# A change to a kernel

A Trainium2 kernel in raw Bass for eight cores. Each change is traced through the code before it is run; then its result is given, and at the end why.

## The inputs

From the reference program:

~~~python
kernel_name = 'mk_sandwich_d1_jaxref_1024_c45f63'
def setup_inputs(seed: int = 0):
    np.random.seed(seed)
    _w = jnp.asarray
    def _L0_attn_setup():
        import jax, jax.numpy as jnp
        import numpy as np
        DIM = 1024
        HEADS = 16
        DIM_HEAD = DIM // HEADS
        key = jax.random.key(seed)
        k_x, k_qkv, k_out_w, k_out_b = jax.random.split(key, 4)
        x = jax.random.normal(k_x, (2, 2048, DIM), dtype=jnp.float32)
        w_qkv = jax.random.normal(k_qkv, (3 * DIM, DIM), dtype=jnp.float32) * (1.0 / np.sqrt(DIM))
        w_out = jax.random.normal(k_out_w, (DIM, DIM), dtype=jnp.float32) * (1.0 / np.sqrt(DIM))
        b_out = jax.random.normal(k_out_b, (DIM,), dtype=jnp.float32) * 0.01
        return {'x': x, 'w_qkv': w_qkv, 'w_out': w_out, 'b_out': b_out}
    _L0_attn_in = _L0_attn_setup()
    def _L0_ffn_setup():
        import jax, jax.numpy as jnp
        import numpy as np
        D_IN, D_HID = (1024, 4096)
        def _ternary(key, shape):
            return jax.random.randint(key, shape, -1, 2).astype(jnp.float32)
        def _tlin(x, w, s):
            return jnp.einsum('bsi,oi->bso', x, w) * s
        key = jax.random.key(seed)
        ks = jax.random.split(key, 12)
        inv = lambda fan: 1.0 / np.sqrt(fan).astype(np.float32)
        return {'x': jax.random.normal(ks[0], (4, 2048, D_IN), dtype=jnp.float32), 'w1_w': _ternary(ks[1], (D_HID, D_IN)), 'w1_s': jax.random.uniform(ks[2], (D_HID,), dtype=jnp.float32) * inv(D_IN), 'w2_w': _ternary(ks[3], (D_HID, D_IN)), 'w2_s': jax.random.uniform(ks[4], (D_HID,), dtype=jnp.float32) * inv(D_IN), 'h1_w': _ternary(ks[5], (D_HID, D_HID)), 'h1_s': jax.random.uniform(ks[6], (D_HID,), dtype=jnp.float32) * inv(D_HID), 'h2_w': _ternary(ks[7], (D_HID, D_HID)), 'h2_s': jax.random.uniform(ks[8], (D_HID,), dtype=jnp.float32) * inv(D_HID), 'w3_w': _ternary(ks[9], (D_IN, D_HID)), 'w3_s': jax.random.uniform(ks[10], (D_IN,), dtype=jnp.float32) * inv(D_HID)}
    _L0_ffn_in = _L0_ffn_setup()
    _d = {
        "L0_attn_x": _L0_attn_in["x"],
        "L0_attn_w_qkv": _L0_attn_in["w_qkv"],
        "L0_attn_w_out": _L0_attn_in["w_out"],
        "L0_attn_b_out": _L0_attn_in["b_out"],
        "L0_ffn_w1_w": _L0_ffn_in["w1_w"],
        "L0_ffn_w1_s": _L0_ffn_in["w1_s"],
        "L0_ffn_w2_w": _L0_ffn_in["w2_w"],
        "L0_ffn_w2_s": _L0_ffn_in["w2_s"],
        "L0_ffn_h1_w": _L0_ffn_in["h1_w"],
        "L0_ffn_h1_s": _L0_ffn_in["h1_s"],
        "L0_ffn_h2_w": _L0_ffn_in["h2_w"],
        "L0_ffn_h2_s": _L0_ffn_in["h2_s"],
        "L0_ffn_w3_w": _L0_ffn_in["w3_w"],
        "L0_ffn_w3_s": _L0_ffn_in["w3_s"],
    }
    _x0 = _d["L0_attn_x"]
    _d["L0_attn_x"] = jax.random.normal(jax.random.fold_in(jax.random.key(seed), 1), (8, 4096, 1024), dtype=_x0.dtype)
    del _x0
    return _d
~~~

## The kernel

This version passes the check below. Parts that the changes do not touch are left out, as marked.

~~~python
import numpy as np
from contextlib import ExitStack
import concourse.bass as bass
import concourse.mybir as mybir
from concourse.bass_utils import run_bass_kernel_spmd
F32 = mybir.dt.float32
BF16 = mybir.dt.bfloat16
AF = mybir.ActivationFunctionType
ALU = mybir.AluOpType
D = 1024
FF = 4096
KD = D // 128
KF = FF // 128
NCORES = 8
EPS = 1e-5
# ... lines 16 to 23 stand in the diff
          [M_H1 + (1880 * i) // (127 - U_W) for i in range(128 - U_W)]
DN_AFTER = 8
E_AFTER = 12
PV_LAST = UNIT_AT[127] + 12
DN_LAST = PV_LAST + 16
OP_T = 61
# ... lines 30 to 35 stand in the diff
    nc = bass.Bass("TRN2", target_bir_lowering=False)
    x_f = nc.dram_tensor("x_f", [D, T], F32, kind="ExternalInput").ap()
    wqkv_s = nc.dram_tensor("wqkv_s", [3 * KD, 128, D], F32, kind="ExternalInput").ap()
    wall_s = nc.dram_tensor("wall_s", [NCH, 128, 4096], F32, kind="ExternalInput").ap()
    bout_s = nc.dram_tensor("bout_s", [128, KD], F32, kind="ExternalInput").ap()
    s1_v = nc.dram_tensor("s1_v", [128, KF], F32, kind="ExternalInput").ap()
    s2_v = nc.dram_tensor("s2_v", [128, KF], F32, kind="ExternalInput").ap()
    h1s_v = nc.dram_tensor("h1s_v", [128, KF], F32, kind="ExternalInput").ap()
    h2s_v = nc.dram_tensor("h2s_v", [128, KF], F32, kind="ExternalInput").ap()
    w3s_v = nc.dram_tensor("w3s_v", [128, KD], F32, kind="ExternalInput").ap()
    out_f = nc.dram_tensor("out_f", [D, T], F32, kind="ExternalOutput").ap()
    q_sc = nc.dram_tensor("q_sc", [KD, 128, T], BF16, kind="Internal").ap()
    ln_sc = nc.dram_tensor("ln_sc", [KD, 128, T], BF16, kind="Internal").ap()
    k_sc = nc.dram_tensor("k_sc", [KD, 128, T], BF16, kind="Internal").ap()
    v_sc = nc.dram_tensor("v_sc", [KD, 128, T], BF16, kind="Internal").ap()
    x1_sc = nc.dram_tensor("x1_sc", [KD, 128, T], F32, kind="Internal").ap()
    wall_b = nc.dram_tensor("wall_b", [NCH, 128, 4096], BF16, kind="Internal").ap()
# ... lines 53 to 61 left out
    with ExitStack() as octx:
        def sem(name):
            return octx.enter_context(nc.semaphore(name))
        def sbuf(ctx, name, cols, dt):
            return ctx.enter_context(nc.sbuf_tensor(name, [128, cols], dt))
        h0_sb = sbuf(octx, "h0_sb", KF * 512, BF16)
        hx_sb = sbuf(octx, "hx_sb", 2 * KD * 512, F32)
        wq_sb = h0_sb[:, 0:8192]
        lnb = [h0_sb[:, 8192 + 4096 * i:8192 + 4096 * (i + 1)] for i in range(2)]
        qt = [hx_sb.bitcast(BF16)[:, 4096 * i:4096 * (i + 1)] for i in range(2)]
        ones = sbuf(octx, "ones", 128, BF16)
        eps = sbuf(octx, "eps", 1, F32)
        bout_sb = sbuf(octx, "bout_sb", KD, F32)
        s1_sb = sbuf(octx, "s1_sb", KF, F32)
        s2_sb = sbuf(octx, "s2_sb", KF, F32)
        h1s_sb = sbuf(octx, "h1s_sb", KF, F32)
        h2s_sb = sbuf(octx, "h2s_sb", KF, F32)
        w3s_sb = sbuf(octx, "w3s_sb", KD, F32)
        psS = [octx.enter_context(nc.psum_tensor(f"psS{i}", [128, 1024], F32)) for i in range(2)]
        psP = octx.enter_context(nc.psum_tensor("psP", [128, 512], F32))
# ... lines 82 to 88 stand in the diff
            sq_sb = sbuf(ctx1, "sq_sb", KD * 512, BF16)
            kt = [sbuf(ctx1, f"kt{i}", KD * 512, BF16) for i in range(2)]
            vt = [sbuf(ctx1, f"vt{i}", KD * 512, BF16) for i in range(2)]
            m_sb = sbuf(ctx1, "m_sb", 512, F32)
            ms_sb = sbuf(ctx1, "ms_sb", 512, F32)
            va_sb = sbuf(ctx1, "va_sb", 512, F32)
            r_sb = sbuf(ctx1, "r_sb", 512, F32)
            tp = [sbuf(ctx1, f"tp{i}", 512, F32) for i in range(2)]
            wv = wkv_sb[:].rearrange("p (oj x) -> p oj x", x=1024)
            a_wq = [sem("a_wq0"), sem("a_wq1"), sem("a_wk"), sem("a_wv")]
            a_x0 = [sem(f"a_x0_{i}") for i in range(4)]
            a_x = [sem("a_x0"), sem("a_x1")]
            a_stq = sem("a_stq")
            a_stl = [sem("a_stl0"), sem("a_stl1")]
            a_stk = [sem("a_stk0"), sem("a_stk1")]
            a_stv = [sem("a_stv0"), sem("a_stv1")]
            a_sq = sem("a_sq")
# ... lines 106 to 110 left out
            a_v = sem("a_v")
# ... lines 112 to 116 left out
            with nc.Block() as block:
                @block.sync
                def _(e):
# ... lines 120 to 130 left out
                    for j in range(NB):
                        if j + 2 < NB:
# ... lines 133 to 139 left out
                        elif j in Q_BLOCKS[2:]:
# ... lines 141 to 146 left out
                                    in_=kt[j % 2][:].rearrange("p (c t) -> p c t", t=512)
                                    ).then_inc(a_stk[j % 2], 16)
                        e.wait_ge(a_ve, 8 * j + 8)
                        e.dma_start(out=v_3d[:, :, col(j)],
                                    in_=vt[j % 2][:].rearrange("p (c t) -> p c t", t=512)
                                    ).then_inc(a_stv[j % 2], 16)
                    e.wait_ge(d_cst, 96)
                    e.wait_ge(a_stq, 16)
                    e.wait_ge(a_stl[0], 32)
                    e.wait_ge(a_stl[1], 48)
                    for s in (*a_stk, *a_stv):
                        e.wait_ge(s, 16 * (NB // 2))
                @block.gpsimd
                def _(e):
                    e.wait_ge(a_x0[2], 16)
                    for oj in range(24):
                        w = wq_sb if oj < 8 else wkv_sb
# ... lines 164 to 169 stand in the diff
                        x_landed(e, j)
                        e.wait_ge(a_st, 2 * j)
                        e.activation(out=sq_sb[:], in_=xt[j % 2][:], func=AF.Square).then_inc(a_sq, 1)
                    def rstd(j):
                        e.wait_ge(a_ln, lnv(j, 4))
                        e.activation(out=va_sb[:], in_=va_sb[:], func=AF.Ln,
                                     bias=eps[:]).then_inc(a_rs, 1)
                        e.wait_ge(a_rs, 2 * j + 1)
                        e.activation(out=r_sb[:], in_=va_sb[:], func=AF.Exp,
                                     scale=-0.5).then_inc(a_rs, 1)
                    e.wait_ge(v_one, 2)
                    for i in range(4):
                        e.wait_ge(a_x0[i], 16)
                        e.activation(out=sq_sb[:, 1024 * i:1024 * (i + 1)],
                                     in_=xt[0][:, 1024 * i:1024 * (i + 1)],
                                     func=AF.Square).then_inc(a_sq, 1)
                    rstd(0)
                    for j in range(NB):
                        if j + 1 < NB:
                            square(j + 1)
                        for oc in range(0 if j == 0 else 8, 16):
# ... lines 191 to 194 left out
                            e.copy(out=(qt if oc < 8 else kt)[j % 2][:, col(oc % 8)],
                                   in_=psF[n % 3][:]).then_inc(a_qc, 1)
                            if oc == 14 and j + 1 < NB:
                                rstd(j + 1)
                        v4 = vt[j % 2][:].rearrange("p (c t d) -> p c t d", t=4, d=128)
                        for i in range(8):
                            t4, g = i // 2, i % 2
                            e.wait_ge(a_v, 8 * j + i + 1)
# ... lines 203 to 207 left out
                def _(e):
                    e.memset(ones[:], 1.0).then_inc(v_one, 1)
                    e.memset(eps[:], EPS).then_inc(v_one, 1)
                    def ln1(j):
# ... lines 212 to 217 left out
                        else:
                            x_landed(e, j)
                            if j >= 2:
                                e.wait_ge(a_v, 8 * (j - 1))
# ... lines 222 to 247 left out
                    for j in range(NB):
                        ln1(j)
                @block.tensor
                def _(e):
# ... lines 252 to 276 left out
                    for j in range(NB):
                        lb = lnb[j % 2]
                        for oc in range(0 if j == 0 else 8, 16):
# ... lines 280 to 282 left out
                            if j == 0 and oc in (0, 2, 8):
                                e.wait_ge(a_wq[(0, 2, 8).index(oc)], (32, 96, 128)[(0, 2, 8).index(oc)])
                            if n >= 3:
                                e.wait_ge(a_qc, n - 2)
                            for k in range(KD):
                                if oc == (0 if j == 0 else 8):
                                    e.wait_ge(a_ln, lnv(j, 6 + 2 * k))
                                m = e.matmul(psF[n % 3][:], w[:, k * 128:(k + 1) * 128],
                                             lb[:, col(k)], start=(k == 0), stop=(k == KD - 1))
                            m.then_inc(a_qk, 1)
                            if oc == 11 and j + 1 < NB:
# ... lines 294 to 296 left out
                        for i in range(8):
# ... lines 298 to 305 left out
                            m.then_inc(a_v, 1)
        with ExitStack() as ctx2:
# ... lines 308 to 324 left out
            mT, vT, rT = (sbuf(ctx2, n, 512, F32) for n in ("mT", "vT", "rT"))
            tT = [sbuf(ctx2, f"tT{i}", 512, F32) for i in range(2)]
            xr_sb = [sbuf(ctx2, f"xr{i}", 512, F32) for i in range(2)]
            cs_sb = [sbuf(ctx2, f"cs{i}", 512, BF16) for i in range(2)]
            qs_sb = [sbuf(ctx2, f"qs{i}", 512, BF16) for i in range(2)]
            e_sb = [e_all[:, i * 1024:(i + 1) * 1024] for i in range(4)]
            acc_sb = [acc_all[:, i * 1024:(i + 1) * 1024] for i in range(2)]
            af_sb = e_all
            sq_sb = acc_all.bitcast(BF16)
            h1o_sb = hx_sb.bitcast(BF16)
            ffn_sb = hx_sb[:, 0:KD * 512]
            x1_sb = hx_sb[:, KD * 512:2 * KD * 512]
            d_w = [sem(f"d_w{i}") for i in range(NS)]
            d_ws = [sem(f"d_ws{i}") for i in range(NS)]
            d_kv = [sem("d_kv0"), sem("d_kv1")]
            d_xr = [sem("d_xr0"), sem("d_xr1")]
            d_x1c = [sem("d_x1c0"), sem("d_x1c1")]
# ... lines 342 to 348 stand in the diff
            p_s = sem("p_s")
            p_pv = sem("p_pv")
            p_dn = sem("p_dn")
            p_op = sem("p_op")
            p_st3 = sem("p_st3")
            p_st2 = sem("p_st2")
            p_stf = sem("p_stf")
            p_f = sem("p_f")
            c_e = sem("c_e")
            c_r = sem("c_r")
            c_af = sem("c_af")
            c_x = sem("c_x")
            c_rs3 = sem("c_rs3")
            c_rs2 = sem("c_rs2")
            c_rsf = sem("c_rsf")
            c_th = sem("c_th")
            c_g = sem("c_g")
            c_cq = sem("c_cq")
            v_sc2 = sem("v_sc2")
            v_acc = sem("v_acc")
            v_pv = sem("v_pv")
            v_o = sem("v_o")
            v_sq = sem("v_sq")
            v_l3 = sem("v_l3")
            v_l2 = sem("v_l2")
            v_lf = sem("v_lf")
            v_w = sem("v_w")
            v_ff = sem("v_ff")
            def chunks(r):
                out = [] if r == 0 else list(range(C_H1 + OP_T))
                out += [C_WO, C_WO + 1] if r < NB else []
                return out + ([] if r == 0 else list(range(C_H1 + OP_T, C_WO)))
            def first(r):
                return 0 if r == 0 else 2 + NCH * (r - 1)
            def place(r, c):
                return first(r) + chunks(r).index(c)
# ... lines 385 to 391 stand in the diff
                @block.gpsimd
                def _(e):
                    def slot_free(r, c):
                        f = 136 * (r - 1)
                        if c >= C_WO:
                            e.wait_ge(p_op, 8 * r + 4 * (c - C_WO + 1))
                        elif c >= C_W3:
                            e.wait_ge(p_f, f + 128 + c - C_W3 + 1)
                        elif c >= C_H1:
                            e.wait_ge(p_f, f + 64 + c - C_H1 + 1)
                        else:
                            e.wait_ge(p_f, f + 4 * (c + 1))
                    order = [(r, c) for r in range(NB + 1) for c in chunks(r)]
                    stores = [0] * NS
                    def kept(i):
                        return order[i][0] == kept_in(order[i][1])
                    def lq_load(i):
                        e.wait_ge(p_q, 8 * (i - 1))
# ... lines 410 to 425 stand in the diff
                            q_store(5)
                            q_store(6)
                        if i >= NS:
# ... lines 429 to 434 stand in the diff
                            landed(e, i - 1)
                            e.dma_start(out=wall_b[order[i - 1][1]], in_=stg[(i - 1) % NS][:]
                                        ).then_inc(d_ws[(i - 1) % NS], 16)
                            stores[(i - 1) % NS] += 1
                @block.sync
                def _(e):
                    def kv_load(g):
                        pc, a = g % 8, g // 8
                        if g >= 2:
# ... lines 444 to 450 stand in the diff
                        e.wait_ge(d_x1s, 16 * (f + 1))
                        for c in range(KD):
                            if 8 * f + c >= 2:
                                fp, cp = divmod(8 * f + c - 2, 8)
                                e.wait_ge(v_lf, 27 * fp + 3 + 3 * (cp + 1))
                            e.dma_start(out=xr_sb[c % 2][:], in_=x1_sc[c][:, col(f)]
                                        ).then_inc(d_x1c[c % 2], 16)
                        e.wait_ge(v_lf, 27 * (f + 1))
                        e.dma_start(out=out_3d[:, :, col(f)],
                                    in_=ffn_sb.rearrange("p (c t) -> p c t", t=512)).then_inc(d_out, 16)
                    kv_load(0)
                    kv_load(1)
                    for r in range(NB + 1):
                        if r >= 2:
                            last_ln(r - 2)
                        if r == NB:
                            break
                        for pc in range(8):
                            if 8 * r + pc + 2 < 8 * NB:
# ... lines 470 to 479 left out
                    last_ln(NB - 1)
                    e.wait_ge(d_out, 16 * NB)
                @block.scalar
                def _(e):
                    def exps(a, u):
                        for i in range(2):
# ... lines 486 to 488 left out
                            if s >= 4:
# ... lines 490 to 494 left out
                                elif tp < 30:
# ... lines 496 to 500 left out
                    def reciprocal(g):
# ... lines 502 to 504 left out
                        e.activation(out=lnr_sb[:], in_=psF[g % 2][:] if g < 8 else psP[:],
# ... lines 506 to 510 left out
                    def rstd(v, out, n, ready, at, done):
                        e.wait_ge(ready, at)
                        e.activation(out=v[:], in_=v[:], func=AF.Ln, bias=eps[:]).then_inc(done, 1)
                        e.wait_ge(done, 2 * n + 1)
                        e.activation(out=out[:], in_=v[:], func=AF.Exp, scale=-0.5).then_inc(done, 1)
                    def tanh(f, oj):
                        n = 32 * f + oj
                        e.wait_ge(p_f, 136 * f + 2 * oj + 1)
                        if n >= 2:
                            e.wait_ge(v_w, 2 * (n - 2) + 1 + (0 if oj >= 2 else 0))
                        e.activation(out=th_sb[oj % 2][:], in_=psF[(2 * oj) % 3][:], func=AF.Tanh,
                                     scale=s1h_sb[:, oj:oj + 1]).then_inc(c_th, 1)
                    def gelu(f, t):
                        out, scale = (h1o_sb, h1s_sb) if t < KF else (h0_sb, h2s_sb)
                        oj = t % KF
                        e.wait_ge(p_f, 136 * f + 64 + t + 1)
                        if t == 0:
# ... lines 528 to 534 stand in the diff
                                     scale=scale[:, oj:oj + 1]).then_inc(c_g, 1)
                    def copy_square(f, oj):
                        e.wait_ge(v_ff, 8 * f + oj + 1)
                        if 8 * f + oj >= 2:
                            e.wait_ge(p_stf, 8 * f + oj - 1)
                        e.copy(out=cs_sb[oj % 2][:], in_=ffn_sb[:, col(oj)]).then_inc(c_cq, 1)
                        e.activation(out=qs_sb[oj % 2][:], in_=ffn_sb[:, col(oj)],
                                     func=AF.Square).then_inc(c_cq, 1)
# ... lines 543 to 549 stand in the diff
                            e.wait_ge(p_op, 8 * a + oc + 1)
                            e.activation(out=af_sb[:, col(oc)], in_=bank[oc % 2], func=AF.Identity,
                                         bias=bout_sb[:, oc:oc + 1]).then_inc(c_af, 1)
                    def x1_square(a, c):
                        e.wait_ge(v_l3, 27 * a + 3 + 3 * (c + 1))
                        if c == 0:
                            e.wait_ge(p_st3, 2 * (a + 1))
                        e.copy(out=ln2_sb[:, col(c)], in_=x1_sb[:, col(c)]).then_inc(c_x, 1)
                        e.activation(out=sq_sb[:, col(c)], in_=x1_sb[:, col(c)],
                                     func=AF.Square).then_inc(c_x, 1)
                    def last_rstd(f):
                        rstd(vT, rT, f, v_lf, 27 * f + 3, c_rsf)
                    e.wait_ge(v_sc2, 2)
                    for r in range(NB + 1):
                        f = r - 1
                        if r == 0:
                            for u in range(128):
                                exps(0, u)
# ... lines 568 to 589 stand in the diff
                        def attend(m):
                            nonlocal u_next
                            if r >= NB:
                                return
                            while u_next < 128 and UNIT_AT[u_next] < m:
                                if u_next % 16 == 1 and u_next > 1:
                                    reciprocal(8 * r + u_next // 16 - 1)
                                exps(r, u_next)
                                u_next += 1
                        if r >= 2:
                            copy_square(f - 1, 7)
                        for oj in range(KF):
                            attend(16 * oj + 8)
                            tanh(f, oj)
                            if oj == 1 and r >= 2:
                                last_rstd(f - 1)
                        for t in range(0, 2 * KF, 2):
# ... lines 607 to 609 left out
                            if t == OP_T - 3 and r < NB:
                                reciprocal(8 * r + 7)
                                outproj(r)
                            if t == OP_T - 1 and r < NB:
                                rstd(vT, rT, r, v_l3, 27 * r + 3, c_rs3)
                        for oj in range(KD - 1):
                            if r < NB:
                                for c in range(3 * oj, min(3 * oj + 3, KD)):
                                    x1_square(r, c)
                            if oj == 3 and r < NB:
                                rstd(vT, rT, r, v_l2, 19 * r + 3, c_rs2)
                            copy_square(f, oj)
                    copy_square(NB - 1, 7)
                    last_rstd(NB - 1)
                @block.vector
                def _(e):
                    def sums(g, tk):
# ... lines 627 to 634 left out
                        elif 2 <= tk < 30:
# ... lines 636 to 647 left out
                    def even_sums(g, tk):
# ... lines 649 to 651 left out
                        if tk == 2:
                            if g >= 2:
                                e.wait_ge(v_acc, acc_at(g - 1))
                            e.tensor_tensor(out=acc, in0=e_sb[(s - 2) % 4], in1=e_sb[s % 4],
                                            op=ALU.add).then_inc(v_acc, 1)
                        elif tk > 2:
                            e.wait_ge(v_acc, acc_at(g) + tk // 2 - 1)
                            e.tensor_tensor(out=acc, in0=acc, in1=e_sb[s % 4],
                                            op=ALU.add).then_inc(v_acc, 1)
                        if tk == 30:
                            e.wait_ge(v_acc, acc_at(g) + 15)
                            if g >= 1:
                                e.wait_ge(p_dn, g)
                            e.tensor_copy(out=hi_sb[:], in_=acc).then_inc(v_acc, 1)
                            e.wait_ge(v_acc, acc_at(g) + 16)
                            e.tensor_tensor(out=lo_sb[:], in0=acc, in1=hi_sb[:],
                                            op=ALU.subtract).then_inc(v_acc, 1)
# ... lines 669 to 675 stand in the diff
                        for i in range(2):
                            sums(8 * a + u // 16, 2 * (u % 16) + i)
                    def product_out(g):
                        e.wait_ge(p_pv, 32 * (g + 1))
                        if g >= 1:
                            e.wait_ge(v_o, g)
                        e.tensor_copy(out=pvc_sb[:], in_=psP[:]).then_inc(v_pv, 1)
                    def normalize(g):
                        e.wait_ge(c_r, 2 * g + 2)
                        e.wait_ge(v_pv, g + 1)
                        if g >= 8 and g % 8 == 0:
                            e.wait_ge(p_op, 8 * (g // 8))
                        e.tensor_tensor(out=o_sb[:, col(g % 8)], in0=pvc_sb[:], in1=rec_sb[:],
                                        op=ALU.mult).then_inc(v_o, 1)
                    def moments(m, v, tmp, sum_ps, sq_ps, done, base, st, st_at):
                        e.wait_ge(st, st_at)
                        e.tensor_scalar(out=m[:], in0=sum_ps, scalar1=1.0 / D,
# ... lines 693 to 733 left out
                    def last_moments(f):
                        e.wait_ge(v_l2, 19 * min(f + 2, NB))
                        if f >= 1:
                            e.wait_ge(v_lf, 27 * f)
                        moments(mT, vT, tT[0], psF[2][:], psP[:], v_lf, 27 * f, p_stf, 8 * (f + 1))
# ... lines 739 to 758 left out
                    def result_out(f, oj):
                        e.wait_ge(p_f, 136 * f + 128 + oj + 1)
                        e.tensor_scalar(out=ffn_sb[:, col(oj)], in0=psF[oj % 2][:],
                                        scalar1=w3s_sb[:, oj:oj + 1], scalar2=None,
                                        op0=ALU.mult).then_inc(v_ff, 1)
                    e.wait_ge(d_cst, 96)
                    e.tensor_scalar(out=s1h_sb[:], in0=s1_sb[:], scalar1=0.5, scalar2=None,
                                    op0=ALU.mult).then_inc(v_sc2, 1)
                    e.wait_ge(v_sc2, 1)
                    e.tensor_tensor(out=s12_sb[:], in0=s1h_sb[:], in1=s2_sb[:],
                                    op=ALU.mult).then_inc(v_sc2, 1)
                    for r in range(NB + 1):
                        f = r - 1
                        if r == 0:
                            for n in range(8):
                                q_out(n)
                            for u in range(128):
                                if u % 16 == 0 and u:
                                    product_out(u // 16 - 1)
# ... lines 778 to 785 stand in the diff
                            ln3_moments(0)
                            for c in range(KD):
                                ln3(0, c)
                            ln2_moments(0)
                            for c in range(KD):
                                ln2(0, c)
                            continue
                        u_next = 0
                        def attend(m):
                            nonlocal u_next
                            if r >= NB:
                                return
                            while u_next < 128 and UNIT_AT[u_next] + E_AFTER <= m:
                                g = 8 * r + u_next // 16 - 1
                                if u_next % 16 == 0 and u_next:
                                    product_out(g)
                                if u_next % 16 == 1 and u_next > 1:
# ... lines 803 to 807 left out
                        for oj in range(KF):
# ... lines 809 to 811 left out
                            e.scalar_tensor_tensor(out=u_sb[oj % 2][:], in0=th_sb[oj % 2][:], scalar=1.0,
                                                   in1=psF[(2 * oj) % 3][:], op0=ALU.add,
# ... lines 814 to 819 left out
                            e.scalar_tensor_tensor(out=h0_sb[:, col(oj)], in0=psF[(2 * oj + 1) % 3][:],
# ... lines 821 to 825 left out
                        if r < NB:
# ... lines 827 to 830 left out
                        for oj in range(KD):
                            if r < NB:
# ... lines 833 to 840 left out
                    last_moments(NB - 1)
                    for c in range(KD):
                        last_ln(NB - 1, c)
                @block.tensor
                def _(e):
# ... lines 846 to 860 left out
                    def products(a, u):
                        for i in range(2):
# ... lines 863 to 878 left out
                            if a == 0 and tk % 2:
                                for hh in range(2):
                                    m = e.matmul(psF[g % 2][hh * 64:(hh + 1) * 64, :], ones[:, 0:64],
                                                 e_sb[s % 4][:, col(hh)], start=(tk == 1), stop=False,
                                                 skip_group_check=True)
                            m.then_inc(p_pv, 1)
                    def row_sums(g):
                        if g >= 8:
                            e.wait_ge(v_pv, g + 1)
                        e.wait_ge(v_acc, acc_at(g + 1))
                        src = (hi_sb[:], lo_sb[:]) if g < 8 else (hi_sb[:], lo_sb[:], e_sb[2], e_sb[3])
                        for i in range(len(src)):
                            for hh in range(2):
                                m = e.matmul((psF[g % 2] if g < 8 else psP)[hh * 64:(hh + 1) * 64, :],
                                             ones[:, 0:64], src[i][:, col(hh)], start=(g >= 8 and i == 0),
                                             stop=(i == len(src) - 1), skip_group_check=True)
                        m.then_inc(p_dn, 1)
                    def q_tile(n, ks=range(KD)):
                        i, oc = divmod(n, 8)
                        if ks[0] == 0:
                            if i >= 2 and oc == 0:
# ... lines 900 to 913 stand in the diff
                                         skip_group_check=True)
                        if ks[-1] == KD - 1:
                            m.then_inc(p_q, 1)
                    def outproj(a):
                        e.wait_ge(v_o, 8 * (a + 1))
                        for oc in range(KD):
                            i = place(a, C_WO + oc // 4)
                            if oc % 4 == 0:
                                landed(e, i)
                            if oc >= 2:
                                e.wait_ge(c_af, 8 * a + oc - 1)
                            w = stg[i % NS][:, (oc % 4) * 1024:(oc % 4 + 1) * 1024]
                            for k in range(KD):
                                m = e.matmul(bank[oc % 2], w[:, k * 128:(k + 1) * 128],
                                             o_sb[:, col(k)], start=(k == 0), stop=(k == KD - 1))
                            m.then_inc(p_op, 1)
# ... lines 930 to 951 left out
                    def last_stats(f, oj):
                        e.wait_ge(c_cq, 16 * f + 2 * (oj + 1))
                        if oj == 0 and f + 1 < NB:
                            e.wait_ge(c_r, 2 * (8 * (f + 1) + 7) + 1)
                        e.matmul(psF[2][:], ones[:], cs_sb[oj % 2][:], start=(oj == 0),
                                 stop=(oj == KD - 1), skip_group_check=True)
                        e.matmul(psP[:], ones[:], qs_sb[oj % 2][:], start=(oj == 0),
                                 stop=(oj == KD - 1), skip_group_check=True).then_inc(p_stf, 1)
                    for r in range(NB + 1):
                        f = r - 1
                        if r == 0:
                            for n in range(8):
                                q_tile(n)
                            for u in range(128):
                                scores(0, u)
                                if u:
# ... lines 968 to 986 stand in the diff
                        sums_next = 0
                        def attend(m):
                            nonlocal u_next, sums_next
                            if r >= NB:
                                return
                            if u_next < 128 and UNIT_AT[u_next] <= m:
                                scores(r, u_next)
                                if u_next:
                                    products(r, u_next - 1)
                                u_next += 1
                            if sums_next < 7 and u_next > 16 * (sums_next + 1) and \
                                    UNIT_AT[16 * (sums_next + 1)] + DN_AFTER <= m:
                                row_sums(8 * r + sums_next)
                                sums_next += 1
                            if m == PV_LAST:
                                products(r, 127)
                            if m == DN_LAST:
                                row_sums(8 * r + 7)
                            if m == OP_AT:
                                outproj(r)
                            if m == ST3_AT:
                                ln3_stats(r)
                        for oj in range(KF):
                            i = place(r, oj // 2)
                            if oj % 2 == 0:
                                landed(e, i)
                            for h in range(2):
                                n = 2 * oj + h
                                w = stg[i % NS][:, (oj % 2) * 2048 + h * 1024:(oj % 2) * 2048 + (h + 1) * 1024]
                                if n >= 3:
                                    e.wait_ge(v_w, 64 * f + n - 2)
# ... lines 1018 to 1028 stand in the diff
                                        e.wait_ge(v_l2, 19 * f + 3 + 2 * (k + 1))
                                    m = e.matmul(psF[n % 3][:], w[:, k * 128:(k + 1) * 128],
                                                 ln2_sb[:, col(k)], start=(k == 0), stop=(k == KD - 1),
                                                 skip_group_check=True)
                                m.then_inc(p_f, 1)
                                if n == 0 and f >= 1:
                                    last_stats(f - 1, 7)
                        for t in range(2 * KF):
                            n = 64 + t
                            i = place(r, C_H1 + t)
                            src = h0_sb if t < KF else h1o_sb
                            attend(M_H1 + 32 * t)
                            landed(e, i)
                            if t < 3:
                                e.wait_ge(v_w, 64 * f + n - 2)
                            else:
                                e.wait_ge(c_g, 64 * f + t - 2)
                            for k in range(KF):
# ... lines 1047 to 1052 left out
                                m = e.matmul(psF[n % 3][:], stg[i % NS][:, k * 128:(k + 1) * 128],
# ... lines 1054 to 1056 left out
                        for oj in range(KD):
# ... lines 1058 to 1063 left out
                            for k in range(KF):
                                if oj == 0:
                                    e.wait_ge(c_g, 64 * f + 32 + k + 1)
                                if oj == 3 and k == 8 and r < NB:
                                    ln2_stats(r)
                                m = e.matmul(psF[oj % 2][:], stg[i % NS][:, k * 128:(k + 1) * 128],
# ... lines 1070 to 1074 left out
                    last_stats(NB - 1, 7)
    return nc
def _stage_weight(w):
    O, I = w.shape
# ... lines 1079 to 1090 left out
def kernel(L0_attn_x, L0_attn_w_qkv, L0_attn_w_out, L0_attn_b_out,
# ... lines 1092 to 1097 left out
    shared = {
        "wqkv_s": _stage_weight(np.asarray(L0_attn_w_qkv, f32)),
        "wall_s": _stage_all(np.asarray(L0_ffn_w1_w, f32), np.asarray(L0_ffn_w2_w, f32),
# ... lines 1101 to 1118 left out
~~~

## The check

Each version is built for the chip and then run in the instruction-level simulator with its race detector on. The run must end, and the outputs must be finite and agree with the reference within bounds. A version can fail by a data race, a semaphore race, a deadlock, NaN or inf, wrong values, a read of memory that it has not written, or a refusal by the build. The simulator fills memory that was never written with NaN and refuses most reads of bytes that still belong to an earlier tile.

## Change 1, to the kernel above

~~~diff
--- before.py
+++ after.py
@@ -16,8 +16,9 @@
 C_W, C_H1, C_H2, C_W3, C_WO = 0, 16, 48, 80, 88
 NCH = 90
 NS = 4
+EARLY = 64
 def kept_in(c):
-    return (0 if c >= 88 else 1) + c % 4
+    return -1 if EARLY <= c < 88 else (0 if c >= 88 else 1) + c % 4
 M_H1, M_H2, M_W3 = 512, 1536, 2560
 U_W = 20
 UNIT_AT = [128 + 19 * u for u in range(U_W)] + \
@@ -30,6 +31,7 @@
 OP_AT = M_H1 + 32 * OP_T
 ST3_AT = OP_AT + 12
 Q_BLOCKS = [6, 7, 1, 2, 3, 4, 5]
+Q_PART = {u: 3 * (u // 4) + u % 4 - 1 for u in range(128) if u % 4}
 def build_program(T):
     NB = T // 512
     TKT = T // 128
@@ -82,7 +84,10 @@
         psF = [octx.enter_context(nc.psum_tensor(f"psF{i}", [128, 512], F32)) for i in range(3)]
         bank = [psS[0][:, 0:512], psS[0][:, 512:1024], psS[1][:, 0:512], psS[1][:, 512:1024]]
         d_cst = sem("d_cst")
+        d_cv = [sem("d_cv0"), sem("d_cv1")]
         v_one = sem("v_one")
+        def convert(e, c):
+            e.dma_start(out=wall_b[c], in_=wall_s[c]).then_inc(d_cv[0 if c < EARLY + 7 else 1], 16)
         with ExitStack() as ctx1:
             wkv_sb = sbuf(ctx1, "wkv_sb", 16 * 1024, BF16)
             xt = [sbuf(ctx1, f"xt{i}", KD * 512, F32) for i in range(2)]
@@ -164,6 +169,9 @@
                         e.dma_start(out=w[:, (oj if oj < 8 else oj - 8) * 1024:
                                           ((oj if oj < 8 else oj - 8) + 1) * 1024],
                                     in_=wqkv_s[oj]).then_inc(a_wq[(oj + 8) // 8 if oj >= 2 else 0], 16)
+                    for j in range(1, NB):
+                        e.wait_ge(a_v, 8 * j)
+                        convert(e, EARLY + j - 1)
                 @block.scalar
                 def _(e):
                     def square(j):
@@ -342,7 +350,7 @@
             d_x1s = sem("d_x1s")
             d_out = sem("d_out")
             d_lq = [sem("d_lq0"), sem("d_lq1")]
-            d_qst = sem("d_qst")
+            d_qst = [sem(f"d_qst{i}") for i in range(len(Q_BLOCKS))]
             p_q = sem("p_q")
             v_q = sem("v_q")
             c_q = sem("c_q")
@@ -385,7 +393,7 @@
             def landed(e, i):
                 e.wait_ge(d_w[i % NS], 16 * (i // NS + 1))
             def q_bank(n):
-                return psF[1 + n % 2] if n < 8 else psF[2] if n < 40 else psF[2 * (n % 2)]
+                return psF[1 + n % 2] if n < 8 else psF[2] if n < 32 else psF[2 * (n % 2)]
             def acc_at(g):
                 return 17 * g if g < 8 else 136 + 31 * (g - 8)
             with nc.Block() as block:
@@ -410,16 +418,18 @@
                         e.dma_start(out=lnb[i % 2].rearrange("p (c t) -> p c t", t=512),
                                     in_=ln_3d[:, :, col(Q_BLOCKS[i])]).then_inc(d_lq[i % 2], 16)
                     def q_store(i):
-                        if i < 5:
+                        if i < 4:
                             e.wait_ge(v_q, 8 * (i + 1))
                         else:
-                            e.wait_ge(c_q, 8 * (i - 4))
+                            e.wait_ge(c_q, 8 * (i - 3))
                         e.dma_start(out=q_3d[:, :, col(Q_BLOCKS[i])],
                                     in_=qt[i % 2].rearrange("p (c t) -> p c t", t=512)
-                                    ).then_inc(d_qst, 16)
+                                    ).then_inc(d_qst[i], 16)
                     for i, (r, c) in enumerate(order):
                         if i == NS:
                             for b in range(5):
+                                for c in range(EARLY + 7 + (17 * b) // 5, EARLY + 7 + (17 * (b + 1)) // 5):
+                                    convert(e, c)
                                 q_store(b)
                                 lq_load(b + 2)
                         if i == NS + 2:
@@ -429,6 +439,9 @@
                             slot_free(*order[i - NS])
                             if kept(i - NS):
                                 e.wait_ge(d_ws[i % NS], 16 * stores[i % NS])
+                        if (r, c) == (1, EARLY):
+                            e.wait_ge(d_cv[0], 16 * 7)
+                            e.wait_ge(d_cv[1], 16 * (88 - EARLY - 7))
                         e.dma_start(out=stg[i % NS][:], in_=wall_s[c] if r <= kept_in(c) else wall_b[c]
                                     ).then_inc(d_w[i % NS], 16)
                         if i >= 1 and kept(i - 1):
@@ -444,7 +457,7 @@
                             e.wait_ge(p_pv, 32 * (g - 1))
                         e.dma_start(out=k_sb[g % 2][:], in_=k_sc[pc]).then_inc(d_kv[g % 2], 16)
                         if pc == 0 and a >= 1:
-                            e.wait_ge(d_qst, 16 * (Q_BLOCKS.index(a) + 1))
+                            e.wait_ge(d_qst[Q_BLOCKS.index(a)], 16)
                         e.dma_start(out=q_sb[g % 2][:], in_=q_sc[pc][:, col(a)]).then_inc(d_kv[g % 2], 16)
                         e.dma_start(out=v_sb[g % 2][:], in_=v_sc[pc]).then_inc(d_kv[g % 2], 16)
                     def last_ln(f):
@@ -528,7 +541,8 @@
                             if f >= 1:
                                 e.wait_ge(d_out, 16 * f)
                             else:
-                                e.wait_ge(d_qst, 16 * len(Q_BLOCKS))
+                                e.wait_ge(d_qst[5], 16)
+                                e.wait_ge(d_qst[6], 16)
                             e.wait_ge(d_x1s, 16 * min(f + 1, NB))
                             e.wait_ge(v_l2, 19 * min(f + 1, NB))
                         e.activation(out=out[:, col(oj)], in_=psF[(64 + t) % 3][:], func=AF.Gelu,
@@ -543,7 +557,7 @@
                     def q_out(n):
                         e.wait_ge(p_q, n + 1)
                         if n % 8 == 0:
-                            e.wait_ge(d_qst, 16 * (n // 8 - 1))
+                            e.wait_ge(d_qst[n // 8 - 2], 16)
                         e.copy(out=qt[n // 8 % 2][:, col(n % 8)], in_=q_bank(n)[:]).then_inc(c_q, 1)
                     def outproj(a):
                         for oc in range(KD):
@@ -568,22 +582,18 @@
                                 if u % 16 == 2 and u > 2:
                                     reciprocal(u // 16 - 1)
                             reciprocal(7)
-                            for n in range(40, 44):
+                            for n in range(32, 37):
                                 q_out(n)
                             outproj(0)
-                            for n in range(44, 48):
+                            for n in range(37, 41):
                                 q_out(n)
                             rstd(vT, rT, 0, v_l3, 3, c_rs3)
-                            for c in range(4):
+                            q_out(41)
+                            for c in range(KD):
                                 x1_square(0, c)
-                            q_out(48)
-                            q_out(49)
-                            for c in range(4, KD):
-                                x1_square(0, c)
-                            q_out(50)
-                            q_out(51)
+                                q_out(42 + c)
                             rstd(vT, rT, 0, v_l2, 3, c_rs2)
-                            for n in range(52, 56):
+                            for n in range(50, 56):
                                 q_out(n)
                             continue
                         u_next = 0
@@ -669,7 +679,7 @@
                     def q_out(n):
                         e.wait_ge(p_q, n + 1)
                         if n % 8 == 0 and n >= 16:
-                            e.wait_ge(d_qst, 16 * (n // 8 - 1))
+                            e.wait_ge(d_qst[n // 8 - 2], 16)
                         e.tensor_copy(out=qt[n // 8 % 2][:, col(n % 8)],
                                       in_=q_bank(n)[:]).then_inc(v_q, 1)
                     def unit(a, u):
@@ -778,8 +788,8 @@
                                 even_sums(u // 16, 2 * (u % 16))
                                 if u % 16 == 3 and u > 3:
                                     normalize(u // 16 - 1)
-                                if u % 4 == 3:
-                                    q_out(8 + u // 4)
+                                if u in Q_PART and Q_PART[u] % 4 == 3:
+                                    q_out(8 + Q_PART[u] // 4)
                             product_out(7)
                             normalize(7)
                             squares(0)
@@ -900,14 +910,14 @@
                                 e.wait_ge(d_lq[i % 2], 16 * (i // 2))
                             if 2 <= n < 8:
                                 e.wait_ge(v_q, n - 1)
-                            elif 8 <= n < 40:
+                            elif 8 <= n < 32:
                                 e.wait_ge(v_q, n)
-                            elif n == 40:
+                            elif n == 32:
                                 e.wait_ge(c_r, 13)
-                            elif n == 41:
-                                e.wait_ge(v_q, 40)
-                            elif n >= 42:
-                                e.wait_ge(c_q, n - 41)
+                            elif n == 33:
+                                e.wait_ge(v_q, 32)
+                            elif n >= 34:
+                                e.wait_ge(c_q, n - 33)
                         for k in ks:
                             m = e.matmul(q_bank(n)[:], wq_sb[:, oc * 1024 + k * 128:oc * 1024 + (k + 1) * 128],
                                          lnb[i % 2][:, col(k)], start=(k == 0), stop=(k == KD - 1),
@@ -968,19 +978,21 @@
                                     products(0, u - 1)
                                 if u % 16 == 1 and u > 1:
                                     row_sums(u // 16 - 1)
-                                q_tile(8 + u // 4, range(2 * (u % 4), 2 * (u % 4) + 2))
+                                if u in Q_PART:
+                                    p = Q_PART[u]
+                                    q_tile(8 + p // 4, range(2 * (p % 4), 2 * (p % 4) + 2))
                             products(0, 127)
                             row_sums(7)
-                            for n in range(40, 44):
+                            for n in range(32, 37):
                                 q_tile(n)
                             outproj(0)
-                            for n in range(44, 48):
+                            for n in range(37, 41):
                                 q_tile(n)
                             ln3_stats(0)
-                            for n in range(48, 52):
+                            for n in range(41, 50):
                                 q_tile(n)
                             ln2_stats(0)
-                            for n in range(52, 56):
+                            for n in range(50, 56):
                                 q_tile(n)
                             continue
                         u_next = 0
@@ -1018,11 +1030,11 @@
                                 elif n < 2 and f >= 1:
                                     e.wait_ge(v_ff, 8 * (f - 1) + 6 + n + 1)
                                 elif n == 0:
-                                    e.wait_ge(c_q, 15)
+                                    e.wait_ge(c_q, 23)
                                 elif f >= 1:
                                     e.wait_ge(v_lf, 27 * (f - 1) + 1)
                                 elif n == 2:
-                                    e.wait_ge(c_q, 16)
+                                    e.wait_ge(c_q, 24)
                                 for k in range(KD):
                                     attend(8 * n + k)
                                     if n == 0:
~~~

### Trace

1. The hunks in order.
- `EARLY = 64`, and `kept_in` returns -1 for 64..87: touches which of `wall_s`/`wall_b` a load reads, and the stores.
- `Q_PART`: indices for the query tiles inside round 0.
- `d_cv` and `convert`: DRAM to DRAM, `wall_s[c]` to `wall_b[c]`.
- Phase 1 gpsimd: seven converts behind `a_v`.
- `d_qst` becomes seven semaphores.
- `q_bank`: boundary 40 becomes 32.
- `q_store`: boundary 5 becomes 4. A new `for c in range(...)` of converts stands at `i == NS`.
- Load loop: waits on `d_cv` at `(1, EARLY)`.
- `kv_load`, `gelu` and both `q_out`: waits on the new `d_qst`.
- Scalar and tensor sequences for tiles 32..55, vector and tensor ones for tiles 8..31; `q_tile` waits; the feed-forward waits 23 and 24.

2. `kept_in`. Chunks 64..87 give -1. `kept(i)` compares a round of at least 0 with -1, so no store is made for them, and `r <= kept_in(c)` is false, so every load reads `wall_b[c]`. Those bytes must come from `convert` alone. Phase 1 runs j = 1..7 and converts 64..70. The second loop runs b = 0..4 with bounds 71+0, 71+3, 71+6, 71+10, 71+13, 71+17, which covers 71..87. All 24 chunks are written once. `d_cv[0]` takes c < 71, seven converts; `d_cv[1]` takes seventeen, and 88-64-7 = 17. Both totals match the waits. Each wait asks for the full sum, so no partial count can meet it. The cast runs on gpsimd, which is where the Trainium skill's DMA page requires a cast to be issued.

3. Are the reads of `wall_b[64..87]` behind the wait? `chunks(1)` is 0..76, then 88, 89, then 77..87. Chunk 64 is the first of the converted ones in that list, and the guard `if (r, c) == (1, EARLY)` stands before its load. By that list the later ones follow on the same issuing engine. This holds only if `c` in the load is the chunk of `order[i]`, which needs a check in the loop body.

4. The loop body, by hand. The outer loop is `for i, (r, c) in enumerate(order):`. Inside it, at `i == NS`, stands `for c in range(EARLY + 7 + (17 * b) // 5, ...): convert(e, c)`. This is a plain Python for statement in the same function, so it rebinds the outer `c`. 
- `order[0]` = (0, 88), `order[1]` = (0, 89), `order[2]` = (1, 0), `order[3]` = (1, 1), `order[4]` = (1, 2).
- At i = 4 = NS, `c` enters as 2. After b = 0 it is 73; after b = 4, whose range is 84..87, it is 87. `q_store` and `lq_load` take their own arguments and do not restore it.
- Then `slot_free(*order[0])` uses `order`, not `c`, so it waits `p_op` at 4 as intended.
- `(1, 87) == (1, 64)` is false, so no `d_cv` wait is issued.
- The load is `wall_s[c] if r <= kept_in(c) else wall_b[c]` with c = 87: `kept_in(87)` = -1, so slot 0 receives `wall_b[87]` instead of `wall_s[2]`.
At i = 5 the enumerate rebinds `c` to 3 and the loop is right again.

5. Is that load of `wall_b[87]` ordered after the convert that writes it? `convert(e, 87)` was issued by gpsimd in b = 4 and increments only `d_cv[1]`. Between it and the load gpsimd waits on `c_q` at 8 inside `q_store(4)`, on `p_q` at 40 inside `lq_load(6)`, and on `p_op` at 4. None of these is a consequence of the convert, and no other engine waits on `d_cv` in the printed lines. Its only wait comes at (1, 64), many loads later. The Trainium skill's DMA page says that two DMAs on one queue are not ordered and that a reader must wait on the writer's completion semaphore. A write of DRAM `wall_b[87]` and a read of it stand unordered. It may well have landed in time by luck, but nothing orders the pair.

6. What follows if it did land: `landed` at place(1, 2) = 4 still counts 16, so nothing stalls. For r = 1, oj = 4 and 5 multiply `ln2_sb` by a `w3` chunk in place of the `w1`/`w2` chunk. Columns 4 and 5 of `h0_sb` for token block 0 are wrong, which spreads through both hidden layers. The output would be finite and wrong for 512 tokens of each core.

7. The remaining places. `Q_PART`: u = 1, 2, 3 give 0, 1, 2; u = 5 gives 3; u = 127 gives 95. Tiles 8..31 take four parts each, and `q_out` fires on part 3. Tile 8 waits `v_q` 8, tile 31 waits 31; all use `psF[2]`, one after another.

8. Tile 32 uses `psF[0]` and waits `c_r` 13, the first reciprocal increment of group 6, the last even group. Tile 33 uses `psF[2]` and waits `v_q` 32. Tile 34 waits `c_q` 1, the copy of tile 32; tile 55 waits 22, tile 53's copy. The banks alternate correctly. Feed-forward n = 0 takes `psF[0]`, last used by tile 54, whose copy is `c_q` 23; n = 2 takes `psF[2]` after tile 55, 24. Both match.

9. Stores: i = 3 waits `v_q` 32, i = 4 waits `c_q` 8 (tiles 32..39), i = 6 waits 24. Buffer reuse: `q_out(16)` waits `d_qst[0]`, `q_out(32)` waits `d_qst[2]`, `q_out(48)` waits `d_qst[4]`. `gelu` waits stores 5 and 6, and scalar has already waited 2, 3 and 4; 0 and 1 precede through vector's waits before its later copies. `kv_load` waits the store of its own block.

10. Can the new sequence stall? Tile 48 needs `lq_load(6)`, issued after `c_q` 8 and `p_q` 40; tensor reaches tiles 39 and 40 first, since `outproj(0)` needs only chunks at i = 0 and 1. Scalar's `q_out(37..40)` and `q_out(42 + c)` follow the tensor order 37..40, `ln3_stats`, 41..49. No cycle appears. The bodies of `ln3_stats` and `ln2_stats` are left out.

11. Weighing. One Python name decides the result: the inner `c` makes load 4 read `wall_b[87]`. That read is unordered with its convert on every schedule, so a race detector would be expected to stop there before outputs are compared. The wrong weights of step 6 come second, certain too but seen only at the comparison. The forecast is a data race in DRAM, with wrong values as the alternative should the detector treat the pair as ordered.

Verdict before the run: it fails with a data race (chance of passing: 3 in 100).

### Result

The version failed with a data race.

~~~text
RaceCondition: Single-core race (core 0)
READ(wall_b) without proper synchronization with prior op WRITE(wall_b) that updates d_cv1 to 272, but this READ only waited on d_cv1 >= 160. Both are SDMA packets (numbered per (queue, engine) ring, over the whole run, in the order their producers registered them): prior is packets on SWDGE queue 0 (qPoolDynamic) engines 0,1,2,3,4,5,6,7,8,9,10,11,12,13,14,15 (#61 on engine 0); current is packets on SWDGE queue 0 (qPoolDynamic) engines 0,1,2,3,4,5,6,7,8,9,10,11,12,13,14,15 (#64 on engine 0): the two DMAs spray these bytes over their engines differently (or the simulator does not know which eng [cut]
Prior Instruction I-2365 :  PL DMACopy out=[dt.bfloat16@wall_b_set+45613056:[[16384, 32], [1, 16384]]] in=[dt.float32@wall_s_set+45613056:[[16384, 32], [1, 16384]]] queue=qPoolDynamic mode=Copy oob_is_err=True cce_op=AluOpType.bypass single_packet=False ant_dge_precooked=False  update:S[d_cv1]+=16
Current Instruction I-2372 :  PL DMACopy out=[dt.bfloat16@stg0_set:[[4096, 128], [1, 4096]]] in=[dt.bfloat16@wall_b_set+45613056:[[4096, 128], [1, 4096]]] queue=qPoolDynamic mode=Copy oob_is_err=True cce_op=AluOpType.bypass single_packet=False ant_dge_precooked=False  update:S[d_w0]+=16
  F
~~~

## Trying a fix

Steps 4 and 5 found this. Offset 45613056 is chunk 87 at 524288 elements each; `stg0` is load 4, and 272 is 16 times the seventeen `d_cv1` converts. The observed 160 covers ten. The inner `for c` is the fault; a repair must preserve the outer chunk.

~~~diff
--- before.py
+++ after.py
@@ -429,6 +429,6 @@
                         if i == NS:
                             for b in range(5):
-                                for c in range(EARLY + 7 + (17 * b) // 5, EARLY + 7 + (17 * (b + 1)) // 5):
-                                    convert(e, c)
+                                for early_c in range(EARLY + 7 + (17 * b) // 5, EARLY + 7 + (17 * (b + 1)) // 5):
+                                    convert(e, early_c)
                                 q_store(b)
                                 lq_load(b + 2)
~~~

With its own loop name, load 4 takes `wall_s[2]` again, and chunk 64 is the first converted chunk read, behind waits for 112 and 272. The converts, stores and totals stay the same. The remaining risk is a second fault the early stop hid: the tile 32 to 55 handoffs, the seven `d_qst` waits, or a left-out bank use in `ln3_stats`. Recounting the printed waits found none, so a pass is expected. Chance of passing: 88 in 100.

The patched version passed the check.

The pass confirms that the inner loop's name was the fault and that no second one lay behind it in the simulator; the patched version was not run on a chip. The patch cures the fault: load 4 reads `wall_s[2]` again. It adds no wait and gives up nothing of the change. No other printed loop shows the slip, and the single hunk was tested alone.

## Why change 1 failed

The rule is the Trainium skill's DMA page: sharing an engine or queue does not order a DMA's read after an earlier DMA's write, so the reader must be issued behind a wait on the writer's completion semaphore. Before the change, the `i == NS` branch bound only `b`, so the outer `c` reached the load intact.

A chip would be harmed too (not run): the read may be stale, and by the code the chunk is wrong even if the convert has landed.

The trace in hindsight. The forecast was right, by the real cause. Step 4 decided it by running i = 4 by hand; step 5 showed that no wait covers convert 87. Step 6 is false in "`landed` at place(1, 2) = 4 still counts 16": 16 * (4 // 4 + 1) is 32, and the load adds 16 to the first 16.

Step 5's list of gpsimd's waits between convert 87 and the load is incomplete: `kept(0)` is true, so `d_ws[0]` at 16 is waited for too. That store was issued at i = 1, before the converts of this loop, so it does not cover convert 87.

Of the credited 160, the ten converts are 71 to 80, likely through `lq_load(4)`, issued after them, whose data tile 39 uses before `p_q` reaches 40; the message does not give that path.

Step 6's wrong chunk for `oj` 4 and 5 was not run to a comparison; the patched version does not have it. Its pass settles, for the simulator only, the doubts about query tiles, `d_qst` and stalls. Step 10 rested partly on left-out `ln3_stats` and `ln2_stats`.

To carry over. When a change nests a Python loop inside another in the same function, check whether the inner target reuses an outer name that later lines still read, and evaluate those lines for a trip that enters the nest.
